# A change to a kernel

A Trainium2 kernel in Tile for eight cores. Each change is traced through the code before it is run; then its result is given, and at the end why.

## The inputs

From the reference program:

~~~python
kernel_name = 'mk_macaron_d1_jaxref_r8_867f2d'
_drawn_inputs = setup_float32
def setup_float32(seed: int=0):
    np.random.seed(seed)
    _w = jnp.asarray
    def _L0_attn_setup():
        import jax, jax.numpy as jnp
        import numpy as np
        B, L, D = (2, 256, 128)
        H, HD = (16, 64)
        LD = 32
        key = jax.random.key(0)
        ks = jax.random.split(key, 6)
        s = lambda fan_in: 1.0 / np.sqrt(fan_in)
        x_bld = jax.random.normal(ks[0], (B, L, D), dtype=jnp.float32)
        Wq = jax.random.normal(ks[1], (D, H, HD), dtype=jnp.float32) * s(D)
        Wkv_down = jax.random.normal(ks[2], (D, LD), dtype=jnp.float32) * s(D)
        Wk_up = jax.random.normal(ks[3], (LD, H, HD), dtype=jnp.float32) * s(LD)
        Wv_up = jax.random.normal(ks[4], (LD, H, HD), dtype=jnp.float32) * s(LD)
        Wout = jax.random.normal(ks[5], (H, HD, D), dtype=jnp.float32) * s(H * HD)
        return {'x_bld': x_bld, 'Wq': Wq, 'Wkv_down': Wkv_down, 'Wk_up': Wk_up, 'Wv_up': Wv_up, 'Wout': Wout}
    _L0_attn_in = _L0_attn_setup()
    def _L0_ffn_setup():
        import jax, jax.numpy as jnp
        import numpy as np
        INT4_QMAX = 7.0
        def simulate_quantize_int4(w):
            scale = jnp.max(jnp.abs(w)) / INT4_QMAX
            q = jnp.clip(jnp.round(w / scale), -8.0, 7.0)
            return q * scale
        key = jax.random.key(0)
        k_x, k_w, k_bias, k_a, k_b = jax.random.split(key, 5)
        d_in, features, rank = (128, 128, 16)
        x = jax.random.normal(k_x, (4, 1024, d_in), dtype=jnp.float32)
        kernel = jax.random.normal(k_w, (d_in, features), dtype=jnp.float32)
        bias = jax.random.normal(k_bias, (features,), dtype=jnp.float32)
        a = jax.random.normal(k_a, (d_in, rank), dtype=jnp.float32) * (1.0 / np.sqrt(d_in))
        b = jax.random.normal(k_b, (rank, features), dtype=jnp.float32) * 0.01
        return {'x': x, 'kernel': kernel, 'bias': bias, 'a': a, 'b': b}
    _L0_ffn_in = _L0_ffn_setup()
    _d = {'L0_attn_x_bld': _L0_attn_in['x_bld'], 'L0_attn_Wq': _L0_attn_in['Wq'], 'L0_attn_Wkv_down': _L0_attn_in['Wkv_down'], 'L0_attn_Wk_up': _L0_attn_in['Wk_up'], 'L0_attn_Wv_up': _L0_attn_in['Wv_up'], 'L0_attn_Wout': _L0_attn_in['Wout'], 'L0_ffn_kernel': _L0_ffn_in['kernel'], 'L0_ffn_bias': _L0_ffn_in['bias'], 'L0_ffn_a': _L0_ffn_in['a'], 'L0_ffn_b': _L0_ffn_in['b']}
    _x0 = _d['L0_attn_x_bld']
    _d['L0_attn_x_bld'] = jax.random.normal(jax.random.fold_in(jax.random.key(0), 1), (16, 512, 128), dtype=_x0.dtype)
    del _x0
    return _d
def setup_float32(seed=0):
    import zlib
    import numpy as np
    out = dict(_drawn_inputs(seed))
    spreads = {}
    factors = {'L0_ffn_a': 8.0, 'L0_ffn_b': 8.0}
    for name, (base, spread) in spreads.items():
        noise = np.random.default_rng([zlib.crc32(name.encode()), seed]).standard_normal(out[name].shape)
        drawn = base * np.exp(spread * noise) if base else spread * noise
        out[name] = jnp.asarray(drawn.astype(out[name].dtype))
    for name, factor in factors.items():
        out[name] = (out[name] * factor).astype(out[name].dtype)
    return out
def setup_inputs():
    return {k: jnp.asarray(v).astype(jnp.bfloat16) for k, v in setup_float32(0).items()}
~~~

## The kernel

This version passes the check below.

~~~python
import concourse.bass as bass
from concourse import mybir
BF = mybir.dt.bfloat16
F32 = mybir.dt.float32
ALU = mybir.AluOpType
ACTF = mybir.ActivationFunctionType
AX = mybir.AxisListType
NT = 8
MAGIC = 12582912.0
R7 = 0.14285714924335479736328125
def input_shard_spec():
    return {"L0_attn_x_bld": (("core_a", "core_b", "hbm"), None, None)}
def kernel(tc, ins, outs):
    nc = tc.nc
    out = outs[0]
    x = ins["L0_attn_x_bld"]
    Wq, Wkv = ins["L0_attn_Wq"], ins["L0_attn_Wkv_down"]
    Wk, Wv, Wo = ins["L0_attn_Wk_up"], ins["L0_attn_Wv_up"], ins["L0_attn_Wout"]
    kern, bias, la, lb = ins["L0_ffn_kernel"], ins["L0_ffn_bias"], ins["L0_ffn_a"], ins["L0_ffn_b"]
    V, S, G, PE = nc.vector, nc.scalar, nc.gpsimd, nc.tensor
    with tc.sbuf_pool(name="cst", bufs=1) as cst, \
         tc.sbuf_pool(name="wk", bufs=2) as wk, \
         tc.sbuf_pool(name="pp", bufs=6) as pp, \
         tc.psum_pool(name="ps", bufs=2) as ps, \
         tc.psum_pool(name="py", bufs=2) as py, \
         tc.psum_pool(name="pm", bufs=2) as pm:
        def m_tile(shape, dt, name):
            return pm.tile(shape, dt, name=name, tag="m")
        x_sb = cst.tile([128, NT, 128], BF, name="x_sb")
        xv = x.rearrange("b (t p) d -> p (b t) d", p=128)
        kern_sb = cst.tile([128, 128], BF, name="kern_sb")
        wq_sb = cst.tile([128, 8, 128], BF, name="wq_sb")
        wk_sb = cst.tile([32, 8, 128], BF, name="wk_sb")
        a_sb = cst.tile([128, 16], BF, name="a_sb")
        b_sb = cst.tile([16, 128], BF, name="b_sb")
        wkv_sb = cst.tile([128, 32], BF, name="wkv_sb")
        bias_bc = cst.tile([128, 128], BF, name="bias_bc")
        wv_sb = cst.tile([32, 8, 128], BF, name="wv_sb")
        wo_sb = cst.tile([128, 8, 128], BF, name="wo_sb")
        nc.sync.dma_start(out=kern_sb[:], in_=kern[:, :])
        S.dma_start(out=x_sb[:, 0:4, :], in_=xv[:, 0:4, :])
        nc.sync.dma_start(out=wq_sb[:], in_=Wq.rearrange("d (p two) k -> d p (two k)", two=2))
        S.dma_start(out=wk_sb[:], in_=Wk.rearrange("c (p two) k -> c p (two k)", two=2))
        nc.sync.dma_start(out=a_sb[:], in_=la[:, :])
        nc.sync.dma_start(out=b_sb[:], in_=lb[:, :])
        nc.sync.dma_start(out=wkv_sb[:], in_=Wkv[:, :])
        nc.sync.dma_start(out=bias_bc[:], in_=bias.rearrange("(o f) -> o f", o=1).to_broadcast((128, 128)))
        nc.sync.dma_start(out=x_sb[:, 4:8, :], in_=xv[:, 4:8, :])
        nc.sync.dma_start(out=wv_sb[:], in_=Wv.rearrange("c (p two) k -> c p (two k)", two=2))
        nc.sync.dma_start(out=wo_sb[:], in_=Wo.rearrange("(p two) k o -> (two k) p o", two=2))
        ones = cst.tile([128, 128], BF, name="ones")
        ident = cst.tile([128, 128], BF, name="ident")
        G.memset(ones[:], 1.0)
        G.affine_select(out=ident[:], in_=ones[:], pattern=[[-1, 128]], base=0, channel_multiplier=1,
                        compare_op=ALU.is_equal, fill=0.0)
        wkT = cst.tile([128, 8, 2, 32], BF, name="wkT")
        G.memset(wkT[:], 0.0)
        wkvZ = cst.tile([128, 4, 128], BF, name="wkvZ")
        G.memset(wkvZ[:], 0.0)
        eps = cst.tile([128, 1], F32, name="eps")
        G.memset(eps[:], 1e-5)
        v1 = cst.tile([128, NT, 33], BF, name="v1")
        G.memset(v1[:], 1.0)
        mhalf = cst.tile([128, 4], F32, name="mhalf")
        G.memset(mhalf[:], -0.5)
        cen = cst.tile([128, 128], BF, name="cen")
        G.tensor_scalar(out=cen[:], in0=ident[:], scalar1=-1.0 / 128, scalar2=None, op0=ALU.add)
        wvT = cst.tile([128, 8, 128], BF, name="wvT")
        x1 = cst.tile([128, NT, 128], BF, name="x1")
        xpb = cst.tile([128, NT, 128], F32, name="xpb")
        x1nT = cst.tile([128, NT, 128], BF, name="x1nT")
        latZ = cst.tile([128, NT, 4, 128], BF, name="latZ")
        qT = cst.tile([128, 2, 4, 512], BF, name="qT")
        r_all = cst.tile([128, NT, 16], F32, name="r_all")
        weff = cst.tile([128, 128], BF, name="weff")
        wc = cst.tile([128, 128], BF, name="wc")
        hb = cst.tile([128, 128], F32, name="hb")
        wqk = cst.tile([128, 4, 128], BF, name="wqk")
        wvo = cst.tile([128, 4, 128], BF, name="wvo")
        osb = cst.tile([128, NT, 128], BF, name="osb")
        recv = cst.tile([128, 8, NT, 128], BF, name="recv")
        def weights_quant():
            small = lambda n: cst.tile([128, 1], F32, name=n)
            amax = cst.tile([128, 1], BF, name="amax")
            V.tensor_reduce(out=amax[:], in_=kern_sb[:], axis=AX.X, op=ALU.max, apply_absolute_value=True)
            pa = m_tile([1, 128], BF, "pa")
            PE.transpose(pa[:], amax[:], ident[:])
            yield
            gmax = cst.tile([1, 1], BF, name="gmax")
            V.tensor_reduce(out=gmax[:], in_=pa[:], axis=AX.X, op=ALU.max)
            pg = m_tile([128, 1], F32, "pg")
            PE.matmul(pg[:], ones[0:1, :], gmax[:], start=True, stop=True)
            yield
            rg, gm, s0, e0, e1, scale = small("rg"), small("gm"), small("s0"), small("e0"), small("e1"), small("scale")
            rinv, d0, d1, nd, hs = small("rinv"), small("d0"), small("d1"), small("nd"), small("hs")
            q0 = cst.tile([128, 128], F32, name="q0")
            q1 = cst.tile([128, 128], F32, name="q1")
            V.tensor_copy(gm[:], pg[:])
            V.reciprocal(rg[:], pg[:])
            V.tensor_scalar(out=s0[:], in0=gm[:], scalar1=R7, scalar2=None, op0=ALU.mult)
            V.tensor_scalar(out=rinv[:], in0=rg[:], scalar1=7.0, scalar2=None, op0=ALU.mult)
            V.scalar_tensor_tensor(out=e0[:], in0=s0[:], scalar=-8.0, in1=gm[:], op0=ALU.mult, op1=ALU.add)
            V.tensor_scalar(out=q0[:], in0=kern_sb[:], scalar1=rinv[:], scalar2=384.0, op0=ALU.mult, op1=ALU.add)
            V.tensor_tensor(out=e1[:], in0=e0[:], in1=s0[:], op=ALU.add)
            V.tensor_scalar(out=q0[:], in0=q0[:], scalar1=-384.0, scalar2=None, op0=ALU.add)
            V.scalar_tensor_tensor(out=scale[:], in0=e1[:], scalar=R7, in1=s0[:], op0=ALU.mult, op1=ALU.add)
            V.scalar_tensor_tensor(out=d0[:], in0=scale[:], scalar=-8.0, in1=gm[:], op0=ALU.mult, op1=ALU.add)
            V.tensor_scalar(out=hs[:], in0=scale[:], scalar1=0.5, scalar2=None, op0=ALU.mult)
            V.tensor_tensor(out=d1[:], in0=d0[:], in1=scale[:], op=ALU.add)
            V.tensor_tensor(out=nd[:], in0=d1[:], in1=rg[:], op=ALU.mult)
            V.scalar_tensor_tensor(out=q1[:], in0=q0[:], scalar=nd[:], in1=q0[:], op0=ALU.mult, op1=ALU.add)
            V.tensor_scalar(out=q1[:], in0=q1[:], scalar1=MAGIC, scalar2=-MAGIC, op0=ALU.add, op1=ALU.add)
            V.tensor_scalar(out=q1[:], in0=q1[:], scalar1=-8.0, scalar2=7.0, op0=ALU.max, op1=ALU.min)
            yield
            pat = m_tile([16, 128], BF, "pat")
            PE.transpose(pat[:], a_sb[:], ident[:])
            aT = cst.tile([16, 128], BF, name="aT")
            S.mul(aT[:], pat[:], 0.5)
            pab = m_tile([128, 128], F32, "pab")
            PE.matmul(pab[:], aT[:], b_sb[:], start=True, stop=True)
            V.scalar_tensor_tensor(out=weff[:], in0=q1[:], scalar=hs[:], in1=pab[:], op0=ALU.mult, op1=ALU.add)
            yield
            pc = m_tile([128, 128], F32, "pc")
            PE.matmul(pc[:], cen[:], weff[:], start=True, stop=True)
            S.copy(wc[:], pc[:])
            yield
        def weights_qk():
            wqT = cst.tile([128, 8, 128], BF, name="wqT")
            pk = m_tile([128, 8, 32], BF, "pk")
            for i in range(8):
                PE.transpose(pk[:, i, :], wk_sb[:, i, :], ident[0:32, 0:32])
            S.copy(wkT[0:64, :, 0, :], pk[0:64, :, :])
            S.copy(wkT[64:128, :, 1, :], pk[64:128, :, :])
            yield
            for half in range(2):
                pt = m_tile([128, 4, 128], BF, "pt")
                for i in range(4):
                    PE.transpose(pt[:, i, :], wq_sb[:, half * 4 + i, :], ident[:])
                S.copy(wqT[:, half * 4:half * 4 + 4, :], pt[:])
                yield
            for r in range(4):
                G.tensor_copy(wkvZ[:, r, 32 * r:32 * r + 32], wkv_sb[:])
            pw = m_tile([128, 8, 64], F32, "pw")
            for i in range(8):
                PE.matmul(pw[:, i, :], wqT[:, i, :], wkT[:, i, :, :], start=(i == 0), stop=(i == 7), skip_group_check=True)
            S.copy(wqk[:], pw[:].rearrange("p (g i) c -> p g (i c)", g=4))
            yield
        def weights_vo():
            G.memset(wvT[:], 0.0)
            pv = m_tile([128, 8, 32], BF, "pv")
            for i in range(8):
                PE.transpose(pv[:, i, :], wv_sb[:, i, :], ident[0:32, 0:32])
            for par in range(2):
                for hh in range(2):
                    V.tensor_copy(
                        wvT[hh * 64:hh * 64 + 64, par::2, par * 64 + hh * 32:par * 64 + hh * 32 + 32],
                        pv[hh * 64:hh * 64 + 64, par::2, :])
            yield
            po = m_tile([128, 4, 128], F32, "po")
            for i in range(8):
                PE.matmul(po[:, i // 2, :], wvT[:, i, :], wo_sb[:, i, :], start=(i == 0), stop=(i == 7),
                          skip_group_check=True)
            V.tensor_copy(wvo[:], po[:])
            yield
        def stats(src, n, fast):
            st = wk.tile([128, 4, 6], F32, name="st")
            mv = wk.tile([128, 4, 2], F32, name="mv")
            rs = wk.tile([128, 4], F32, name="rs")
            for i in range(n):
                V.bn_stats(out=st[:, i, :], in_=src[:, i, :])
            for i in range(n):
                V.bn_aggr(out=mv[:, i, :], in_=st[:, i, :])
            ve = wk.tile([128, 4], F32, name="ve")
            if fast:
                S.activation(ve[:, 0:n], mv[:, 0:n, 1], ACTF.Ln, bias=eps[:])
                S.activation(rs[:, 0:n], ve[:, 0:n], ACTF.Exp, scale=-0.5)
            else:
                G.tensor_scalar(out=ve[:, 0:n], in0=mv[:, 0:n, 1], scalar1=1e-5, scalar2=None, op0=ALU.add)
                G.tensor_tensor(out=rs[:, 0:n], in0=ve[:, 0:n], in1=mhalf[:, 0:n], op=ALU.pow)
            return mv, rs
        def apply(src, mv, rs, n, dst):
            for i in range(n):
                V.tensor_scalar(out=dst[:, i, :], in0=src[:, i, :], scalar1=mv[:, i, 0:1], scalar2=rs[:, i:i + 1],
                                op0=ALU.subtract, op1=ALU.mult)
        def front(t0, n, head):
            b, c0 = t0 // 4, (t0 % 4) * 128
            ts = slice(t0, t0 + n)
            N = n * 128
            cp = S.copy if head else V.tensor_copy
            pt = m_tile([128, n, 128], BF, "ptx")
            xnT = wk.tile([128, 4, 128], BF, name="xnT")
            mv, rs = stats(x_sb[:, ts, :], n, head)
            yield
            if head:
                xn = wk.tile([128, 4, 128], BF, name="xn")
                apply(x_sb[:, ts, :], mv, rs, n, xn)
            for i in range(n):
                PE.transpose(pt[:, i, :], xn[:, i, :] if head else x_sb[:, t0 + i, :], ident[:])
            cp(xnT[:, 0:n, :], pt[:])
            yield
            G.tensor_tensor(out=xpb[:, ts, :], in0=x_sb[:, ts, :], in1=hb[:].unsqueeze(1).to_broadcast((128, n, 128)), op=ALU.add)
            pf = m_tile([128, n, 128], F32, "pf")
            for i in range(n):
                PE.matmul(pf[:, i, :], xnT[:, i, :], weff[:] if head else wc[:], start=(i == 0), stop=(i == n - 1),
                          skip_group_check=True)
            if head:
                V.tensor_tensor(out=x1[:, ts, :], in0=pf[:], in1=xpb[:, ts, :], op=ALU.add)
            else:
                for i in range(n):
                    V.scalar_tensor_tensor(out=x1[:, t0 + i, :], in0=pf[:, i, :], scalar=rs[:, i:i + 1],
                                           in1=xpb[:, t0 + i, :], op0=ALU.mult, op1=ALU.add)
            yield
            xn2 = wk.tile([128, 4, 128], BF, name="xn2")
            mv, rs = stats(x1[:, ts, :], n, head)
            yield
            apply(x1[:, ts, :], mv, rs, n, xn2)
            pt2 = m_tile([128, n, 128], BF, "pt2")
            for i in range(n):
                PE.transpose(pt2[:, i, :], xn2[:, i, :], ident[:])
            cp(x1nT[:, ts, :], pt2[:])
            yield
            xT = x1nT[:, ts, :].rearrange("p t c -> p (t c)")
            if n == 1:
                pl = m_tile([128, 4, 128], F32, "pl")
                for j in range(4):
                    PE.matmul(pl[:, j, :], wkvZ[:, j, :], xT, start=(j == 0), stop=(j == 3), skip_group_check=True)
                cp(latZ[:, t0, :, :], pl[:])
                pq = m_tile([128, 4, 128], F32, "pq")
                for g in range(4):
                    PE.matmul(pq[:, g, :], wqk[:, g, :], xT, start=(g == 0), stop=(g == 3), skip_group_check=True)
                V.tensor_copy(qT[:, b, :, c0:c0 + N], pq[:])
            else:
                for j in range(4):
                    pl = m_tile([128, n, 128], F32, "pl")
                    PE.matmul(pl[:], wkvZ[:, j, :], xT, start=True, stop=True)
                    V.tensor_copy(latZ[:, ts, j, :], pl[:])
                    yield
                    pq = m_tile([128, N], F32, "pq")
                    PE.matmul(pq[:], wqk[:, j, :], xT, start=True, stop=True)
                    V.tensor_copy(qT[:, b, j, c0:c0 + N], pq[:])
                    yield
            pvv = m_tile([128, n, 32], F32, "pvv")
            for i in range(n):
                PE.matmul(pvv[:, i, :], x1nT[:, t0 + i, :], wkv_sb[:], start=(i == 0), stop=(i == n - 1), skip_group_check=True)
            V.tensor_copy(v1[:, ts, 0:32], pvv[:])
            yield
        def tail(b, qt, yn, last):
            t = b * 4 + qt
            pt = m_tile([128, 4, 128], BF, "pty")
            for g in range(4):
                PE.transpose(pt[:, g, :], yn[:, g, :, :].rearrange("p a c -> p (a c)"), ident[:])
            ynT = wk.tile([128, 4, 128], BF, name="ynT")
            V.tensor_copy(ynT[:], pt[:])
            yield
            po = m_tile([128, 128], F32, "pox")
            for g in range(4):
                PE.matmul(po[:], ynT[:, g, :], wvo[:, g, :], start=(g == 0), stop=(g == 3))
            x2 = wk.tile([128, 1, 128], BF, name="x2")
            V.tensor_tensor(out=x2[:, 0, :], in0=po[:], in1=x1[:, t, :], op=ALU.add)
            yield
            x2b = wk.tile([128, 128], F32, name="x2b")
            pt3 = m_tile([128, 128], BF, "pt3")
            PE.transpose(pt3[:], x2[:, 0, :], ident[:])
            xT3 = wk.tile([128, 128], BF, name="xT3")
            V.tensor_copy(xT3[:], pt3[:])
            mv, rs = stats(x2, 1, last)
            G.tensor_tensor(out=x2b[:], in0=x2[:, 0, :], in1=hb[:], op=ALU.add)
            yield
            pf = m_tile([128, 128], F32, "pf3")
            PE.matmul(pf[:], xT3[:], wc[:], start=True, stop=True)
            V.scalar_tensor_tensor(out=osb[:, t, :], in0=pf[:], scalar=rs[:, 0:1], in1=x2b[:], op0=ALU.mult, op1=ALU.add)
            yield
        def drain(*gens):
            gens = list(gens)
            while gens:
                for g in list(gens):
                    if next(g, 0) == 0:
                        gens.remove(g)
        order = [(0, 0), (0, 1), (0, 2), (0, 3), (1, 3), (1, 2), (1, 1), (1, 0)]
        chunks = []
        for b, qt in order:
            for jp in range(2):
                kbs = [qt] + list(range(qt))
                for i, kb in enumerate(kbs):
                    chunks.append((b, qt, jp, kb, i == 0, i == len(kbs) - 1))
        state = {}
        bg = []
        def emit_S(c):
            b, qt, jp, kb, first, last = c
            s = ps.tile([128, 2, 4, 128], F32, name="s")
            for jj in range(2):
                PE.matmul(s[:, jj, :, :], latZ[:, b * 4 + kb, jp * 2 + jj, :],
                          qT[:, b, :, qt * 128:qt * 128 + 128], start=True, stop=True)
            p = pp.tile([128, 2, 4, 128], BF, name="p")
            S.activation(p[:], s[:], ACTF.Exp, scale=0.125)
            if kb == qt:
                G.affine_select(out=p[:], in_=p[:], pattern=[[0, 8], [1, 128]], base=0, channel_multiplier=-1,
                                compare_op=ALU.is_ge, fill=0.0)
            return p
        def emit_AV(c, p):
            b, qt, jp, kb, first, last = c
            t = b * 4 + qt
            if first:
                state["y", t, jp] = py.tile([128, 4, 2, 33], F32, name="y")
                if jp == 0:
                    state["yn", t] = wk.tile([128, 4, 4, 32], BF, name="yn")
            y, yn = state["y", t, jp], state["yn", t]
            for g in range(4):
                for jj in range(2):
                    PE.matmul(y[:, g, jj, :], p[:, jj, g, :], v1[:, b * 4 + kb, :],
                              start=first and g == 0 and jj == 0, stop=last and g == 3 and jj == 1,
                              skip_group_check=True)
            if last:
                rr = r_all[:, t, jp * 8:jp * 8 + 8].rearrange("p (g j) -> p g j", g=4)
                V.reciprocal(rr, y[:, :, :, 32])
                V.tensor_tensor(out=yn[:, :, jp * 2:jp * 2 + 2, :], in0=y[:, :, :, 0:32],
                                in1=rr.unsqueeze(3).to_broadcast((128, 4, 2, 32)), op=ALU.mult)
                if jp == 1:
                    bg.append(("tail", t, tail(b, qt, yn, t == 4)))
        def bg_step(k=1):
            for _ in range(k):
                while bg:
                    if next(bg[0][2], 0) == 0:
                        done.append(bg.pop(0)[1])
                        continue
                    break
        done = []
        def need(t):
            while any(kind == "front" and t in tt for kind, tt, _ in bg):
                bg_step()
        ov = out.rearrange("(r b) (t p) d -> p r (b t) d", r=8, p=128)
        with tc.collective(replica_groups=[list(range(8))], shared_outs=[recv[:]], sems=2) as cc:
            G.tensor_scalar(out=hb[:], in0=bias_bc[:], scalar1=0.5, scalar2=None, op0=ALU.mult)
            wq_g, qk_g, f0 = weights_quant(), weights_qk(), front(0, 1, True)
            next(wq_g), next(f0), next(wq_g), next(f0), next(wq_g), next(wq_g)
            next(f0), next(f0), next(qk_g), next(qk_g), next(qk_g)
            drain(qk_g)
            drain(f0, wq_g)
            bg.append(("front", (1,), front(1, 1, False)))
            bg.append(("front", (2, 3), front(2, 2, False)))
            bg.append(("w", (), weights_vo()))
            bg.append(("front", (4, 5, 6, 7), front(4, 4, False)))
            pend = []
            LAG = 2
            for i, c in enumerate(chunks):
                need(c[0] * 4 + c[1])
                p = emit_S(c)
                pend.append((c, p))
                if len(pend) > LAG:
                    emit_AV(*pend.pop(0))
                bg_step(2)
            while pend:
                emit_AV(*pend.pop(0))
                bg_step(2)
            while bg:
                bg_step()
            for b in range(2):
                inc = cc.remote_dma_broadcast_einops(recv[:, :, b * 4:b * 4 + 4, :], osb[:, b * 4:b * 4 + 4, :],
                                                     remote_sem=cc.sems[b], repeat="R p t c -> S p R t c")
                cc.wait_inc(cc.sems[b], inc, acquire=[recv[:, :, b * 4:b * 4 + 4, :]])
                for r in range(8):
                    nc.sync.dma_start(out=ov[:, r, b * 4:b * 4 + 4, :], in_=recv[:, r, b * 4:b * 4 + 4, :])
~~~

## The check

Each version is built for the chip and then run in the instruction-level simulator with its race detector on. The run must end, and the outputs must be finite and agree with the reference within bounds. A version can fail by a data race, a semaphore race, a deadlock, NaN or inf, wrong values, a read of memory that it has not written, or a refusal by the build. The simulator fills memory that was never written with NaN and refuses most reads of bytes that still belong to an earlier tile. Tile gives a tile its slot at its first write; tiles of one tag take their slots in the order in which the code first writes them, while other ready work may be reordered; a deadlock over slots is found when the kernel is built.

## Change 1, to the kernel above

~~~diff
--- before.py
+++ after.py
@@ -1,5 +1,6 @@
 import concourse.bass as bass
 from concourse import mybir
+from concourse.libnrt import PhysicalAddress, get_dma_mask_from_physical, logical_to_physical_core_id
 BF = mybir.dt.bfloat16
 F32 = mybir.dt.float32
 ALU = mybir.AluOpType
@@ -39,10 +40,11 @@
         wo_sb = cst.tile([128, 8, 128], BF, name="wo_sb")
         nc.sync.dma_start(out=kern_sb[:], in_=kern[:, :])
         S.dma_start(out=x_sb[:, 0:4, :], in_=xv[:, 0:4, :])
+        nc.sync.dma_start(out=a_sb[:], in_=la[:, :])
+        S.dma_start(out=wk_sb[:], in_=Wk.rearrange("c (p two) k -> c p (two k)", two=2))
+        S.preload_act_table_set("natural_log_exp_and_others")
+        nc.sync.dma_start(out=b_sb[:], in_=lb[:, :])
         nc.sync.dma_start(out=wq_sb[:], in_=Wq.rearrange("d (p two) k -> d p (two k)", two=2))
-        S.dma_start(out=wk_sb[:], in_=Wk.rearrange("c (p two) k -> c p (two k)", two=2))
-        nc.sync.dma_start(out=a_sb[:], in_=la[:, :])
-        nc.sync.dma_start(out=b_sb[:], in_=lb[:, :])
         nc.sync.dma_start(out=wkv_sb[:], in_=Wkv[:, :])
         nc.sync.dma_start(out=bias_bc[:], in_=bias.rearrange("(o f) -> o f", o=1).to_broadcast((128, 128)))
         nc.sync.dma_start(out=x_sb[:, 4:8, :], in_=xv[:, 4:8, :])
@@ -50,42 +52,46 @@
         nc.sync.dma_start(out=wo_sb[:], in_=Wo.rearrange("(p two) k o -> (two k) p o", two=2))
         ones = cst.tile([128, 128], BF, name="ones")
         ident = cst.tile([128, 128], BF, name="ident")
-        G.memset(ones[:], 1.0)
+        cen = cst.tile([128, 128], BF, name="cen")
+        wkT = cst.tile([128, 8, 2, 32], BF, name="wkT")
+        wkvZ = cst.tile([128, 640], BF, name="wkvZ")
+        eps = cst.tile([128, 1], F32, name="eps")
+        mhalf = cst.tile([128, 4], F32, name="mhalf")
+        v1 = cst.tile([128, NT, 33], BF, name="v1")
+        wvT = cst.tile([128, 8, 128], BF, name="wvT")
+        recv = cst.tile([128, 8, NT, 128], BF, name="recv")
+        V.memset(ones[:], 1.0)
+        G.memset(cen[:], -1.0 / 128)
         G.affine_select(out=ident[:], in_=ones[:], pattern=[[-1, 128]], base=0, channel_multiplier=1,
                         compare_op=ALU.is_equal, fill=0.0)
-        wkT = cst.tile([128, 8, 2, 32], BF, name="wkT")
-        G.memset(wkT[:], 0.0)
-        wkvZ = cst.tile([128, 4, 128], BF, name="wkvZ")
-        G.memset(wkvZ[:], 0.0)
-        eps = cst.tile([128, 1], F32, name="eps")
-        G.memset(eps[:], 1e-5)
-        v1 = cst.tile([128, NT, 33], BF, name="v1")
-        G.memset(v1[:], 1.0)
-        mhalf = cst.tile([128, 4], F32, name="mhalf")
-        G.memset(mhalf[:], -0.5)
-        cen = cst.tile([128, 128], BF, name="cen")
-        G.tensor_scalar(out=cen[:], in0=ident[:], scalar1=-1.0 / 128, scalar2=None, op0=ALU.add)
-        wvT = cst.tile([128, 8, 128], BF, name="wvT")
+        G.affine_select(out=cen[:], in_=cen[:], pattern=[[-1, 128]], base=0, channel_multiplier=1,
+                        compare_op=ALU.not_equal, fill=127.0 / 128)
+        V.memset(wkT[:], 0.0)
+        V.memset(wkvZ[:], 0.0)
+        V.memset(eps[:], 1e-5)
+        V.memset(v1[:], 1.0)
+        V.memset(mhalf[:], -0.5)
+        V.memset(wvT[:], 0.0)
+        G.memset(recv[:, :, 6:8, :], 0.0)
         x1 = cst.tile([128, NT, 128], BF, name="x1")
         xpb = cst.tile([128, NT, 128], F32, name="xpb")
         x1nT = cst.tile([128, NT, 128], BF, name="x1nT")
+        xT = cst.tile([128, NT, 128], BF, name="xT")
         latZ = cst.tile([128, NT, 4, 128], BF, name="latZ")
         qT = cst.tile([128, 2, 4, 512], BF, name="qT")
         r_all = cst.tile([128, NT, 16], F32, name="r_all")
         weff = cst.tile([128, 128], BF, name="weff")
         wc = cst.tile([128, 128], BF, name="wc")
-        hb = cst.tile([128, 128], F32, name="hb")
+        hb = cst.tile([128, 128], BF, name="hb")
         wqk = cst.tile([128, 4, 128], BF, name="wqk")
         wvo = cst.tile([128, 4, 128], BF, name="wvo")
         osb = cst.tile([128, NT, 128], BF, name="osb")
-        recv = cst.tile([128, 8, NT, 128], BF, name="recv")
         def weights_quant():
             small = lambda n: cst.tile([128, 1], F32, name=n)
             amax = cst.tile([128, 1], BF, name="amax")
             V.tensor_reduce(out=amax[:], in_=kern_sb[:], axis=AX.X, op=ALU.max, apply_absolute_value=True)
             pa = m_tile([1, 128], BF, "pa")
             PE.transpose(pa[:], amax[:], ident[:])
-            yield
             gmax = cst.tile([1, 1], BF, name="gmax")
             V.tensor_reduce(out=gmax[:], in_=pa[:], axis=AX.X, op=ALU.max)
             pg = m_tile([128, 1], F32, "pg")
@@ -138,15 +144,14 @@
                     PE.transpose(pt[:, i, :], wq_sb[:, half * 4 + i, :], ident[:])
                 S.copy(wqT[:, half * 4:half * 4 + 4, :], pt[:])
                 yield
-            for r in range(4):
-                G.tensor_copy(wkvZ[:, r, 32 * r:32 * r + 32], wkv_sb[:])
             pw = m_tile([128, 8, 64], F32, "pw")
             for i in range(8):
                 PE.matmul(pw[:, i, :], wqT[:, i, :], wkT[:, i, :, :], start=(i == 0), stop=(i == 7), skip_group_check=True)
             S.copy(wqk[:], pw[:].rearrange("p (g i) c -> p g (i c)", g=4))
+            V.tensor_copy(wkvZ[:].rearrange("p (r z) -> p r z", z=160)[:, :, 0:32],
+                          wkv_sb[:].unsqueeze(1).to_broadcast((128, 4, 32)))
             yield
         def weights_vo():
-            G.memset(wvT[:], 0.0)
             pv = m_tile([128, 8, 32], BF, "pv")
             for i in range(8):
                 PE.transpose(pv[:, i, :], wv_sb[:, i, :], ident[0:32, 0:32])
@@ -178,74 +183,52 @@
                 G.tensor_scalar(out=ve[:, 0:n], in0=mv[:, 0:n, 1], scalar1=1e-5, scalar2=None, op0=ALU.add)
                 G.tensor_tensor(out=rs[:, 0:n], in0=ve[:, 0:n], in1=mhalf[:, 0:n], op=ALU.pow)
             return mv, rs
-        def apply(src, mv, rs, n, dst):
+        def norm(src, mv, rs, i, dst):
+            V.tensor_scalar(out=dst, in0=src, scalar1=mv[:, i, 0:1], scalar2=rs[:, i:i + 1],
+                            op0=ALU.subtract, op1=ALU.mult)
+        rs1 = {}
+        def raw(t0, n, on_act):
+            cp = S.copy if on_act else V.tensor_copy
+            mv, rs = stats(x_sb[:, t0:t0 + n, :], n, on_act)
             for i in range(n):
-                V.tensor_scalar(out=dst[:, i, :], in0=src[:, i, :], scalar1=mv[:, i, 0:1], scalar2=rs[:, i:i + 1],
-                                op0=ALU.subtract, op1=ALU.mult)
-        def front(t0, n, head):
-            b, c0 = t0 // 4, (t0 % 4) * 128
-            ts = slice(t0, t0 + n)
-            N = n * 128
-            cp = S.copy if head else V.tensor_copy
+                rs1[t0 + i] = rs[:, i:i + 1]
             pt = m_tile([128, n, 128], BF, "ptx")
-            xnT = wk.tile([128, 4, 128], BF, name="xnT")
-            mv, rs = stats(x_sb[:, ts, :], n, head)
-            yield
-            if head:
-                xn = wk.tile([128, 4, 128], BF, name="xn")
-                apply(x_sb[:, ts, :], mv, rs, n, xn)
             for i in range(n):
-                PE.transpose(pt[:, i, :], xn[:, i, :] if head else x_sb[:, t0 + i, :], ident[:])
-            cp(xnT[:, 0:n, :], pt[:])
-            yield
-            G.tensor_tensor(out=xpb[:, ts, :], in0=x_sb[:, ts, :], in1=hb[:].unsqueeze(1).to_broadcast((128, n, 128)), op=ALU.add)
-            pf = m_tile([128, n, 128], F32, "pf")
-            for i in range(n):
-                PE.matmul(pf[:, i, :], xnT[:, i, :], weff[:] if head else wc[:], start=(i == 0), stop=(i == n - 1),
+                PE.transpose(pt[:, i, :], x_sb[:, t0 + i, :], ident[:])
+            cp(xT[:, t0:t0 + n, :], pt[:])
+            yield
+        def bias_add(t0, n):
+            G.tensor_tensor(out=xpb[:, t0:t0 + n, :], in0=x_sb[:, t0:t0 + n, :],
+                            in1=hb[:].unsqueeze(1).to_broadcast((128, n, 128)), op=ALU.add)
+        def front(t, on_act, act_rs):
+            b, c0 = t // 4, (t % 4) * 128
+            cp = S.copy if on_act else V.tensor_copy
+            pf = m_tile([128, 128], F32, "pf")
+            PE.matmul(pf[:], xT[:, t, :], wc[:], start=True, stop=True)
+            V.scalar_tensor_tensor(out=x1[:, t, :], in0=pf[:], scalar=rs1[t], in1=xpb[:, t, :], op0=ALU.mult, op1=ALU.add)
+            xn2 = wk.tile([128, 128], BF, name="xn2")
+            mv, rs = stats(x1[:, t:t + 1, :], 1, act_rs)
+            norm(x1[:, t, :], mv, rs, 0, xn2[:])
+            yield
+            pt2 = m_tile([128, 128], BF, "pt2")
+            PE.transpose(pt2[:], xn2[:], ident[:])
+            cp(x1nT[:, t, :], pt2[:])
+            yield
+            pl = m_tile([128, 4, 128], F32, "pl")
+            for j in range(4):
+                PE.matmul(pl[:, j, :], wkvZ[:, j * 128:j * 128 + 128], x1nT[:, t, :], start=(j == 0), stop=(j == 3),
                           skip_group_check=True)
-            if head:
-                V.tensor_tensor(out=x1[:, ts, :], in0=pf[:], in1=xpb[:, ts, :], op=ALU.add)
-            else:
-                for i in range(n):
-                    V.scalar_tensor_tensor(out=x1[:, t0 + i, :], in0=pf[:, i, :], scalar=rs[:, i:i + 1],
-                                           in1=xpb[:, t0 + i, :], op0=ALU.mult, op1=ALU.add)
-            yield
-            xn2 = wk.tile([128, 4, 128], BF, name="xn2")
-            mv, rs = stats(x1[:, ts, :], n, head)
-            yield
-            apply(x1[:, ts, :], mv, rs, n, xn2)
-            pt2 = m_tile([128, n, 128], BF, "pt2")
-            for i in range(n):
-                PE.transpose(pt2[:, i, :], xn2[:, i, :], ident[:])
-            cp(x1nT[:, ts, :], pt2[:])
-            yield
-            xT = x1nT[:, ts, :].rearrange("p t c -> p (t c)")
-            if n == 1:
-                pl = m_tile([128, 4, 128], F32, "pl")
-                for j in range(4):
-                    PE.matmul(pl[:, j, :], wkvZ[:, j, :], xT, start=(j == 0), stop=(j == 3), skip_group_check=True)
-                cp(latZ[:, t0, :, :], pl[:])
-                pq = m_tile([128, 4, 128], F32, "pq")
-                for g in range(4):
-                    PE.matmul(pq[:, g, :], wqk[:, g, :], xT, start=(g == 0), stop=(g == 3), skip_group_check=True)
-                V.tensor_copy(qT[:, b, :, c0:c0 + N], pq[:])
-            else:
-                for j in range(4):
-                    pl = m_tile([128, n, 128], F32, "pl")
-                    PE.matmul(pl[:], wkvZ[:, j, :], xT, start=True, stop=True)
-                    V.tensor_copy(latZ[:, ts, j, :], pl[:])
-                    yield
-                    pq = m_tile([128, N], F32, "pq")
-                    PE.matmul(pq[:], wqk[:, j, :], xT, start=True, stop=True)
-                    V.tensor_copy(qT[:, b, j, c0:c0 + N], pq[:])
-                    yield
-            pvv = m_tile([128, n, 32], F32, "pvv")
-            for i in range(n):
-                PE.matmul(pvv[:, i, :], x1nT[:, t0 + i, :], wkv_sb[:], start=(i == 0), stop=(i == n - 1), skip_group_check=True)
-            V.tensor_copy(v1[:, ts, 0:32], pvv[:])
-            yield
-        def tail(b, qt, yn, last):
-            t = b * 4 + qt
+            cp(latZ[:, t, :, :], pl[:])
+            pq = m_tile([128, 4, 128], F32, "pq")
+            for g in range(4):
+                PE.matmul(pq[:, g, :], wqk[:, g, :], x1nT[:, t, :], start=(g == 0), stop=(g == 3), skip_group_check=True)
+            V.tensor_copy(qT[:, b, :, c0:c0 + 128], pq[:])
+            yield
+            pvv = m_tile([128, 32], F32, "pvv")
+            PE.matmul(pvv[:], x1nT[:, t, :], wkv_sb[:], start=True, stop=True)
+            V.tensor_copy(v1[:, t, 0:32], pvv[:])
+            yield
+        def tail(t, yn, last):
             pt = m_tile([128, 4, 128], BF, "pty")
             for g in range(4):
                 PE.transpose(pt[:, g, :], yn[:, g, :, :].rearrange("p a c -> p (a c)"), ident[:])
@@ -262,29 +245,21 @@
             pt3 = m_tile([128, 128], BF, "pt3")
             PE.transpose(pt3[:], x2[:, 0, :], ident[:])
             xT3 = wk.tile([128, 128], BF, name="xT3")
-            V.tensor_copy(xT3[:], pt3[:])
             mv, rs = stats(x2, 1, last)
-            G.tensor_tensor(out=x2b[:], in0=x2[:, 0, :], in1=hb[:], op=ALU.add)
+            (S.copy if last else V.tensor_copy)(xT3[:], pt3[:])
+            (V if last else G).tensor_tensor(out=x2b[:], in0=x2[:, 0, :], in1=hb[:], op=ALU.add)
             yield
             pf = m_tile([128, 128], F32, "pf3")
             PE.matmul(pf[:], xT3[:], wc[:], start=True, stop=True)
             V.scalar_tensor_tensor(out=osb[:, t, :], in0=pf[:], scalar=rs[:, 0:1], in1=x2b[:], op0=ALU.mult, op1=ALU.add)
             yield
-        def drain(*gens):
-            gens = list(gens)
-            while gens:
-                for g in list(gens):
-                    if next(g, 0) == 0:
-                        gens.remove(g)
-        order = [(0, 0), (0, 1), (0, 2), (0, 3), (1, 3), (1, 2), (1, 1), (1, 0)]
         chunks = []
-        for b, qt in order:
+        for t in range(NT):
             for jp in range(2):
-                kbs = [qt] + list(range(qt))
+                kbs = [t % 4] + list(range(t % 4))
                 for i, kb in enumerate(kbs):
-                    chunks.append((b, qt, jp, kb, i == 0, i == len(kbs) - 1))
+                    chunks.append((t // 4, t % 4, jp, kb, i == 0, i == len(kbs) - 1))
         state = {}
-        bg = []
         def emit_S(c):
             b, qt, jp, kb, first, last = c
             s = ps.tile([128, 2, 4, 128], F32, name="s")
@@ -316,30 +291,59 @@
                 V.tensor_tensor(out=yn[:, :, jp * 2:jp * 2 + 2, :], in0=y[:, :, :, 0:32],
                                 in1=rr.unsqueeze(3).to_broadcast((128, 4, 2, 32)), op=ALU.mult)
                 if jp == 1:
-                    bg.append(("tail", t, tail(b, qt, yn, t == 4)))
-        def bg_step(k=1):
-            for _ in range(k):
-                while bg:
-                    if next(bg[0][2], 0) == 0:
-                        done.append(bg.pop(0)[1])
-                        continue
-                    break
-        done = []
+                    tails.append((t, tail(t, yn, t == NT - 1)))
+        fronts, tails = [], []
+        def step(q):
+            while q:
+                if next(q[0][1], 0) == 0:
+                    t = q.pop(0)[0]
+                    if q is tails:
+                        finished(t)
+                    continue
+                return True
+            return False
         def need(t):
-            while any(kind == "front" and t in tt for kind, tt, _ in bg):
-                bg_step()
+            while any(tt == t for tt, _ in fronts):
+                step(fronts)
         ov = out.rearrange("(r b) (t p) d -> p r (b t) d", r=8, p=128)
-        with tc.collective(replica_groups=[list(range(8))], shared_outs=[recv[:]], sems=2) as cc:
-            G.tensor_scalar(out=hb[:], in0=bias_bc[:], scalar1=0.5, scalar2=None, op0=ALU.mult)
-            wq_g, qk_g, f0 = weights_quant(), weights_qk(), front(0, 1, True)
-            next(wq_g), next(f0), next(wq_g), next(f0), next(wq_g), next(wq_g)
-            next(f0), next(f0), next(qk_g), next(qk_g), next(qk_g)
-            drain(qk_g)
-            drain(f0, wq_g)
-            bg.append(("front", (1,), front(1, 1, False)))
-            bg.append(("front", (2, 3), front(2, 2, False)))
-            bg.append(("w", (), weights_vo()))
-            bg.append(("front", (4, 5, 6, 7), front(4, 4, False)))
+        def broadcast(i, t0, n):
+            inc = cc.remote_dma_broadcast_einops(recv[:, :, t0:t0 + n, :], osb[:, t0:t0 + n, :],
+                                                 remote_sem=cc.sems[i], repeat="R p t c -> S p R t c")
+            cc.wait_inc(cc.sems[i], inc, acquire=[recv[:, :, t0:t0 + n, :]])
+            for r in range(8):
+                nc.sync.dma_start(out=ov[:, r, t0:t0 + n, :], in_=recv[:, r, t0:t0 + n, :])
+        def finished(t):
+            if t == 3:
+                broadcast(0, 0, 4)
+            if t == 5:
+                broadcast(1, 4, 2)
+        with tc.collective(replica_groups=[list(range(8))], shared_outs=[recv[:]], sems=4) as cc:
+            S.mul(hb[:], bias_bc[:], 0.5)
+            bias_add(0, 1)
+            bias_add(1, 3)
+            wq_g, qk_g, f0 = weights_quant(), weights_qk(), front(0, True, True)
+            next(wq_g)
+            for _ in raw(0, 4, True):
+                pass
+            next(wq_g)
+            next(qk_g)
+            next(wq_g)
+            next(qk_g), next(qk_g)
+            next(wq_g)
+            for _ in range(3):
+                next(f0, 0), next(qk_g, 0)
+            for _ in f0:
+                pass
+            f1 = front(1, True, True)
+            for _ in f1:
+                pass
+            fronts.append((2, front(2, False, False)))
+            fronts.append((3, front(3, False, False)))
+            fronts.append((-1, weights_vo()))
+            bias_add(4, 4)
+            fronts.append((-1, raw(4, 4, False)))
+            for t in range(4, NT):
+                fronts.append((t, front(t, False, False)))
             pend = []
             LAG = 2
             for i, c in enumerate(chunks):
@@ -348,15 +352,28 @@
                 pend.append((c, p))
                 if len(pend) > LAG:
                     emit_AV(*pend.pop(0))
-                bg_step(2)
+                step(tails)
+                step(fronts)
             while pend:
                 emit_AV(*pend.pop(0))
-                bg_step(2)
-            while bg:
-                bg_step()
-            for b in range(2):
-                inc = cc.remote_dma_broadcast_einops(recv[:, :, b * 4:b * 4 + 4, :], osb[:, b * 4:b * 4 + 4, :],
-                                                     remote_sem=cc.sems[b], repeat="R p t c -> S p R t c")
-                cc.wait_inc(cc.sems[b], inc, acquire=[recv[:, :, b * 4:b * 4 + 4, :]])
-                for r in range(8):
-                    nc.sync.dma_start(out=ov[:, r, b * 4:b * 4 + 4, :], in_=recv[:, r, b * 4:b * 4 + 4, :])
+                step(tails)
+            while tails:
+                step(tails)
+            for arm in tc.SwitchCoreId([mybir.EngineType.Pool], n=128):
+                rank = arm.logical % 8
+                root = logical_to_physical_core_id(arm.logical - rank, trn_type="TRN2")
+                me = arm.pa.phys
+                for i, t in enumerate((6, 7)):
+                    if rank:
+                        pa = PhysicalAddress.from_phys(root)
+                        cc.remote_dma(recv[:, rank, t, :], osb[:, t, :], remote_sem=cc.sems[2 + i], pid=pa.pnc,
+                                      routing_id=pa.rid, dma_engine_mask=get_dma_mask_from_physical(me, root))
+                    else:
+                        total = sum(bin(get_dma_mask_from_physical(
+                            logical_to_physical_core_id(arm.logical + r, trn_type="TRN2"), me)).count("1")
+                            for r in range(1, 8))
+                        G.tensor_copy(recv[:, 0, t, :], osb[:, t, :])
+                        cc.wait_inc(cc.sems[2 + i], total, acquire=[recv[:, :, t, :]])
+            for t in (6, 7):
+                for r in range(0, 8, 2):
+                    (nc.sync if r % 4 else S).dma_start(out=ov[:, r:r + 2, t, :], in_=recv[:, r:r + 2, t, :])
~~~

### Trace

1. The hunks, in diff order.
   - A libnrt import is added.
   - The loads of `a_sb`, `wk_sb`, `b_sb` and `wq_sb` are reordered, and an activation table preload is added.
   - Constants: most memsets move to `V`, `cen` is built by `affine_select`, `wkvZ` becomes `[128, 640]`, `wvT` is cleared up front, `recv[:, :, 6:8, :]` is zeroed, `xT` `[128, 8, 128]` is new, and `hb` becomes BF.
   - `weights_quant` loses one `yield`. `weights_qk` fills `wkvZ` with one strided copy. `weights_vo` loses its memset.
   - `apply` becomes `norm`. `rs1 = {}` and `raw` are new, with `bias_add`. `front` handles one token tile `t` and reads `rs1[t]`.
   - `tail` moves some engines. The chunk order becomes 0 to 7. The queues become `fronts` and `tails`.
   - The collective uses four semaphores. Tiles 0-3 and 4-5 are broadcast, and tiles 6 and 7 go by `remote_dma` to rank 0 inside `SwitchCoreId`.
   - The pools are untouched: `wk` has `bufs=2` and the PSUM pool `pm` has `bufs=2` with one tag `"m"`. The body of `stats` that allocates `st`, `mv`, `rs` and `ve` is also untouched.

2. Loads and constants. Could the 160-column stride put the copies of `wkv_sb` in the wrong place? Copy r covers columns 160r to 160r+31. The matmul block j is columns 128j to 128j+127, so copy j sits at 32j inside block j: 0, 32, 64, 96. The other columns are zero from `V.memset(wkvZ[:], 0.0)`. This matches the old layout.

3. `cen`: memset to -1/128, then `not_equal` keeps off-diagonal values and fills the diagonal with 127/128. That is ident minus 1/128, as before, and 127/128 is exact in bf16. `hb` is a bf16 bias times 0.5, a power of two, so narrowing costs nothing for normal values. `wvT` is cleared once and its blocks are written once.

4. Raw `x` instead of normalised `x` in the first front: `xT` times `wc` is scaled by `rs1[t]`. `wc` is the centred `weff`, so the mean drops out; the old non-head path used the same algebra. `wc` is written in the last part of `weights_quant`: four `next(wq_g)` calls now end after `S.copy(wc[:], pc[:])`, because one yield is gone. The remaining yields follow `pg`, the `q1` chain, `weff` and `wc`, which makes four. It is therefore written before `f0` reads it.

5. Lifetime of `rs1`. `raw` stores `rs1[t0 + i] = rs[:, i:i + 1]`, and this `rs` is the tile `rs = wk.tile([128, 4], F32, name="rs")` from `stats`. The tag is its name and there are two slots. How many later `rs` tiles are first written before the last read of this one? The head, in code order:
   - `raw(0, 4, True)`: rs number 1, slot A, written by `S.activation(rs[:, 0:n], ve[:, 0:n], ACTF.Exp, scale=-0.5)`.
   - `front(0, True, True)`: reads `rs1[0]`, then its own `stats` creates rs number 2, slot B.
   - `front(1, True, True)`: reads `rs1[1]`, then `stats` creates rs number 3. It needs a slot. Number 2 is dead after the `norm` of tile 0, but number 1 must be considered with it.

6. Does number 3 necessarily take slot A, or can it take B? If slots come from a free pool, B is free once `norm` of tile 0 has run, so number 3 could take B while number 1 stays in A. If slots rotate strictly, number 3 waits for number 1. Both readings need testing.

7. Strict rotation. Number 1 is released after all its accessors, and the last are the reads `scalar=rs1[t]` for t = 2 and t = 3. Those sit in `front(2)` and `front(3)`, queued after `f1` has been fully emitted. Could they run early, since other ready work may be reordered? The instruction reading `rs1[2]` also reads `pf` of `front(2)`, a tile of tag `"m"`. Tag `"m"` tiles are first written in code order, and before that `pf` come `pt2`, `pl`, `pq` and `pvv` of `front(1)`. `pt2` is written by `PE.transpose(pt2[:], xn2[:], ident[:])`, and `xn2` comes from `norm` with rs number 3. So number 3 waits for the read of `rs1[3]`, which waits for `pf` of tile 3, which waits for `pt2` of tile 1, which waits for number 3. That is a closed cycle with no exit.

8. Free pool. Number 3 takes B and `front(1)` proceeds. `front(2)` reads `rs1[2]`, then makes number 4 in B; `front(3)` reads `rs1[3]`, freeing A. This half would survive. The later group: `raw(4, 4, False)` makes an rs held until `front(7)`, and `tail` also makes `rs` tiles, each held from `stats` to the final `scalar_tensor_tensor` one yield later. With one slot held, fronts and tails share the other. In `tail`, the step that makes rs yields before `pf3` is written; `step(fronts)` may then emit a front's first step, which makes an rs and uses it before `pf3` in code order. That front's rs needs the tail's slot, whose release waits for the instruction reading `pf3`.

9. Does that also close? `pf3` is tag `"m"`, and comes after any `m` tile the interleaved front wrote: `pf` in that first step, which does not need the new rs. Its `pt2` comes in the next `fronts` step, after the following `step(tails)` emits `pf3`. So `pf3` can be reached unless extra `need` calls run several front steps between. `need(4)` to `need(7)` do exactly that, running `step(fronts)` until the wanted front is gone. A tail paused between its two steps would then wait behind a `pt2`. Whether one is paused there depends on the step count, so this is possible, not certain.

10. The tail of the kernel, briefly. On ranks other than 0, tiles 6 and 7 of `recv` stay zero and are still written to `out`; whether those copies are compared is not shown. `recv` is zeroed before the collective opens. The mask counts use sender then receiver on both sides; the increment rule of `remote_dma` is not printed.

11. Weighing. The slot cycle of step 7 lies in the head, before any output exists, and is found when the kernel is built. It comes from keeping a two-slot `rs` tile alive across `front(0)` to `front(3)`; only the free-pool reading weakens it, and step 9 leaves a second opening there. Wrong zeros on other ranks would come only later. A deadlock is the forecast.

Verdict before the run: it deadlocks (chance of passing: 14 in 100).

### Result

The version read memory that it had not written, or went out of bounds.

~~~text
concourse.bass_interp.WorkerFailure: Worker process crashed during simulation: 1 (exit code 1), 2 (exit code 1), 3 (exit code 1), 4 (exit code 1), 5 (exit code 1), 6 (exit code 1), 7 (exit code 1), 8 (exit code 1)
Worker 1 raised RuntimeError: Attempt to read data for sbuf tensor wvo_168 (id: 37) accessed memory that's uninitialized
(The other workers' errors are in this exception's `raised`, and on stderr.)
~~~

## Why change 1 failed

Another version passed the same check. Against the failing version:

~~~diff
--- before.py
+++ after.py
@@ -337,9 +337,9 @@
             f1 = front(1, True, True)
             for _ in f1:
                 pass
+            fronts.append((-1, weights_vo()))
             fronts.append((2, front(2, False, False)))
             fronts.append((3, front(3, False, False)))
-            fronts.append((-1, weights_vo()))
             bias_add(4, 4)
             fronts.append((-1, raw(4, 4, False)))
             for t in range(4, NT):
~~~

The message names `wvo`. Its only writer is `V.tensor_copy(wvo[:], po[:])` at the end of `weights_vo()`; its reader is `PE.matmul(po[:], ynT[:, g, :], wvo[:, g, :], ...)` in the second part of `tail`. The change put these in separate queues, each advanced once per trip by `step(tails)` and `step(fronts)`.

In the failing version `fronts` begins with `front(2)` and `front(3)`, four yields each, then `weights_vo()`. With `LAG = 2`, trip i = 3 emits the AV of chunk 1, which appends tail 0, and `step(tails)` runs its first part. Trip 4 runs its second part and emits the read of `wvo`. The queue gives `front(2)` trips 0 to 3 and `front(3)` trips 4 to 7, so `weights_vo()` starts in trip 8 and writes `wvo` in trip 9. Tail 1 reads `wvo` in trip 8, also too early.

The rule: Tile takes dependencies from the order in which the code emits accesses, so a read emitted first gets no wait on a later write.

The repair moves `fronts.append((-1, weights_vo()))` to the front: its two parts run in trips 0 and 1, before trip 4. That cures the fault. A chip would be harmed: tiles 0 and 1 would be multiplied by leftover SBUF bytes (not run).

The trace in hindsight. No step visited the place. Step 1 recorded that the queues become `fronts` and `tails`, but no step asked whether `fronts.append((-1, weights_vo()))` still runs before `tail` reads `wvo`. In the old kernel the single list `bg` protected this: `weights_vo()` was appended before any tail, and `bg_step` always worked on `bg[0]`. `need(t)` does not help, since it waits only for a front numbered `t`, while `weights_vo()` carries -1. Counting trips 0 to 4 by hand shows the read first.

Step 7 argued only under strict rotation of the two `rs` slots; step 11 went wrong in making that reading the deciding case. The failing version was built and reached simulation, and the passing version has the same `rs1` reads and `stats` calls, so no such cycle exists in either. Step 9's possible cycle is likewise not borne out: the queue order shifts by the repair, but the same held `rs` and the same `need` calls stand in the passing version. Its claim that `need(4)` to `need(7)` run several front steps is false: in the failing version fronts 4 to 7 are popped in trips 15, 19, 23 and 27, and those calls first come in trips 20, 22, 26 and 32, so they run none. Step 10's zero tiles on ranks other than 0 also stand there.

To carry over. When a change splits one work queue into two that advance independently, count trips for every buffer written by an item of one queue and read by an item of the other, and confirm that the write is emitted first.
